# A change to a kernel

A Trainium2 kernel in raw Bass. Each change is traced through the code before it is run; then its result is given, and at the end why.

## The inputs

From the reference program:

~~~python
kernel_name = 'mk_sandwich_d1_jaxref_r4_da72ca'
_drawn_inputs = setup_inputs
def setup_inputs(seed: int=0):
    np.random.seed(seed)
    _w = jnp.asarray
    def _L0_attn_setup():
        import jax, jax.numpy as jnp
        import numpy as np
        DIM = 256
        DIM_HEAD = 64
        HEADS = DIM // DIM_HEAD
        B, N = (2, 512)
        LN_EPS = 1e-05
        RMS_EPS = 1e-08
        def _rmsnorm(x, gamma):
            d = x.shape[-1]
            norm = jnp.linalg.norm(x, axis=-1, keepdims=True) * d ** (-0.5)
            return x / jnp.maximum(norm, RMS_EPS) * gamma
        def _layernorm(x, gamma, beta):
            mu = jnp.mean(x, axis=-1, keepdims=True)
            var = jnp.var(x, axis=-1, keepdims=True)
            return (x - mu) * jax.lax.rsqrt(var + LN_EPS) * gamma + beta
        key = jax.random.key(seed)
        ks = jax.random.split(key, 8)
        s = DIM ** (-0.5)
        return {'x': jax.random.normal(ks[0], (B, N, DIM), dtype=jnp.float32), 'ln_gamma': jnp.ones((DIM,), jnp.float32), 'ln_beta': jnp.zeros((DIM,), jnp.float32), 'q_gamma': jnp.ones((DIM_HEAD,), jnp.float32), 'k_gamma': jnp.ones((DIM_HEAD,), jnp.float32), 'w_q': jax.random.normal(ks[1], (DIM, DIM), jnp.float32) * s, 'w_k': jax.random.normal(ks[2], (DIM, DIM), jnp.float32) * s, 'w_v': jax.random.normal(ks[3], (DIM, DIM), jnp.float32) * s, 'w_o': jax.random.normal(ks[4], (DIM, DIM), jnp.float32) * s, 'b_o': jnp.zeros((DIM,), jnp.float32)}
    _L0_attn_in = _L0_attn_setup()
    def _L0_ffn_setup():
        import jax, jax.numpy as jnp
        import numpy as np
        B, S, H, E = (2, 2048, 256, 8)
        SCALE = 0.5
        key = jax.random.key(seed)
        k1, k2 = jax.random.split(key)
        x = jax.random.normal(k1, (B, S, H), dtype=jnp.float32)
        gate_w = jax.random.normal(k2, (E, H), dtype=jnp.float32) * 0.02
        coeff = SCALE * (1.0 + 0.05 * jnp.arange(E, dtype=jnp.float32))
        expert_w = coeff[:, None, None] * jnp.eye(H, dtype=jnp.float32)
        return {'x': x, 'gate_w': gate_w, 'expert_w': expert_w}
    _L0_ffn_in = _L0_ffn_setup()
    _d = {'L0_attn_x': _L0_attn_in['x'], 'L0_attn_ln_gamma': _L0_attn_in['ln_gamma'], 'L0_attn_ln_beta': _L0_attn_in['ln_beta'], 'L0_attn_q_gamma': _L0_attn_in['q_gamma'], 'L0_attn_k_gamma': _L0_attn_in['k_gamma'], 'L0_attn_w_q': _L0_attn_in['w_q'], 'L0_attn_w_k': _L0_attn_in['w_k'], 'L0_attn_w_v': _L0_attn_in['w_v'], 'L0_attn_w_o': _L0_attn_in['w_o'], 'L0_attn_b_o': _L0_attn_in['b_o'], 'L0_ffn_gate_w': _L0_ffn_in['gate_w'], 'L0_ffn_expert_w': _L0_ffn_in['expert_w']}
    _x0 = _d['L0_attn_x']
    _d['L0_attn_x'] = jax.random.normal(jax.random.fold_in(jax.random.key(seed), 1), (2, 2048, 256), dtype=_x0.dtype)
    del _x0
    return _d
def setup_inputs(seed=0):
    import zlib
    import numpy as np
    out = dict(_drawn_inputs(seed))
    spreads = {'L0_attn_ln_gamma': (1.0, 0.2),
     'L0_attn_ln_beta': (0.0, 0.1),
     'L0_attn_q_gamma': (1.0, 0.2),
     'L0_attn_k_gamma': (1.0, 0.2),
     'L0_attn_b_o': (0.0, 0.1)}
    factors = {}
    for name, (base, spread) in spreads.items():
        noise = np.random.default_rng([zlib.crc32(name.encode()), seed]).standard_normal(out[name].shape)
        drawn = base * np.exp(spread * noise) if base else spread * noise
        out[name] = jnp.asarray(drawn.astype(out[name].dtype))
    for name, factor in factors.items():
        out[name] = (out[name] * factor).astype(out[name].dtype)
    return out
~~~

## The kernel

This version passes the check below. Parts that the changes do not touch are left out, as marked.

~~~python
import math
from contextlib import ExitStack
import concourse.bass as bass
from concourse import mybir
def build(nc, x, wqkvT, woT, weT, wgT, ln_gamma, ln_beta, q_gamma, k_gamma, b_o, out):
    f32, f32r, u32 = mybir.dt.float32, mybir.dt.float32r, mybir.dt.uint32
    f16, bf16 = mybir.dt.float16, mybir.dt.bfloat16
    ALU, ACT, AX = mybir.AluOpType, mybir.ActivationFunctionType, mybir.AxisListType
    P = 128
    NB, N, D = x.shape
    DH = q_gamma.shape[0]
    H = D // DH
# ... lines 13 to 16 left out
    NG = NT // TG
    QB = 1024
    NQB = N // QB
    QT = QB // P
# ... lines 21 to 33 left out
    NTOK = NB * N
# ... lines 35 to 45 left out
    DG = D + NE
    NP = NT // 2
    MS = NT + 2 * TG
    BY_POOL = (NB - 1) * NP
    with ExitStack() as ctx:
        def sb(name, shape, dt):
            return ctx.enter_context(nc.sbuf_tensor(name, shape, dt))
# ... lines 53 to 96 left out
        at = (NPR - IN_K) * 2 * RW
# ... lines 98 to 123 left out
        eps = sb("eps", [P, 2], f32)
# ... lines 125 to 129 left out
        qmD = sb("qmD", [H, H], f32)
        top, root2, quot = (sb(n, [P, H], f32) for n in ("top", "root2", "quot"))
        nbias = sb("nbias", [P, NQB, H], f32)
        rl = sb("rl", [P, 2, QT], f32)
        e_f2 = e_f32[:, 2 * QB:]
        dump = [e_f32[:, i * D:(i + 1) * D] for i in range(4)]
        def scratch(at, shape, rows=P):
            n = math.prod(shape)
            a = e_f2[0:rows, at:at + n]
            return a.rearrange("p (a b) -> p a b", b=shape[1]) if len(shape) == 2 else a
        MT = 2 * max(gb - ga for _, ga, gb in PASSES)
        gs, prank, pge, prow = (scratch(i * MT * NE, (MT, NE)) for i in range(4))
        pz, pdn, pon, pdd, pup = (scratch(4 * MT * NE + i * NE, (NE,)) for i in range(5))
        prowf = scratch(4 * MT * NE + 5 * NE, (MT,))
        LATE = NSL - 2 * EARLY
        MARKS = (len(PASSES) + 1) * NE
        v32 = v_mm[:, :, :].rearrange("p a c -> p (a c)").bitcast(f32)
        tcmp = v32[0:1, 0:LATE * MARKS].rearrange("p (a b) -> p a b", b=MARKS)
        tnew = v32[0:1, LATE * MARKS:LATE * MARKS + LATE]
        fcmp = sb("fcmp", [1, 2 * EARLY, NE], f32)
        fnew = sb("fnew", [1, 2 * EARLY], f32)
# ... lines 151 to 157 stand in the diff
        absent = e_x[:, :, :].rearrange("p s n -> p (s n)")[:, 0:2 * RW].bitcast(u32)
        zero8 = sb("zero8", [P, NE], f32)
        chunk_id = sb("chunk_id", [1, NSL], f32)
        cnt, chk, old, full = (sb(n, [P, 2, NE], f32) for n in ("cnt", "chk", "old", "full"))
        inc = sb("inc", [P, len(PASSES) + 2, NE], f32)
        rowat = sb("rowat", [P, NB * NT], u32)
        eoff = sb("eoff", [1, NSL], u32)
        usum, usd, urs = (sb(n, [P, 2, 2], f32) for n in ("usum", "usd", "urs"))
        banks = ctx.enter_context(nc.psum_tensor("banks", [P, 8 * BANK], f32))
        def bank(i, n=1):
            return banks[:, i * BANK:(i + n) * BANK]
        ps_S = [bank(2 * i, 2) for i in range(3)]
        ps_O = bank(6, 2).rearrange("p (b c) -> p b c", c=BANK)[:, :, 0:QT // 2 * (DH + 1)].rearrange(
            "p b (q c) -> p b q c", c=DH + 1)
        ps_T = bank(0, 2).rearrange("p (k c) -> p k c", k=KH)
        ps_QK = [bank(2), bank(3)]
        ps_V = [bank(4)[:, 0:D], bank(5)[:, 0:D]]
        ps_VG = [bank(4)[:, 0:DG], bank(5)[:, 0:DG]]
        ps_TQ = bank(6).bitcast(f16)[:, 0:H * P]
        ps_TK = bank(7).bitcast(f16)[:, 0:H * P]
        ps_TQK = bank(6, 2).bitcast(f16).rearrange("p (a c) -> p a c", a=2)[:, :, 0:H * P].rearrange("p a (h n) -> p a h n", h=H)
        ps_Y = [[bank(2 + i % 2 * 2 + t)[:, 0:DG] for t in range(2)] for i in range(NP)]
# ... lines 180 to 191 left out
        ps_gm = bank(5)[:, 0:NE]
        WSLOTS = NT // 2 // KH
        raw_we = x_all[:, 0:KH * WSLOTS, :].rearrange("p (k e) d -> p k e d", k=KH)
        raw_q = q_T[:, :].bitcast(f32)
        raw_wqkv = raw_q[:, 0:KH * 3 * D].rearrange("p (k n) -> p k n", k=KH)
        raw_wo = raw_q[:, KH * 3 * D:KH * 4 * D].rearrange("p (k n) -> p k n", k=KH)
        raw_wg = sb("raw_wg", [P, KH, NE], f32)
        CQ, CESC, CV, CIV = (c_[:, i:i + 1] for i in range(4))
        CESC2 = c_[:, 16:17]
        tmp = [c_[:, i:i + 1] for i in range(4, 16)]
        def sems(names):
            return [sem("s_" + n) for n in names.split()]
        s_x, s_small, s_wq, s_wo, s_we, s_init, s_sc = (sem("s_" + n) for n in "x small wq wo we init sc".split())
        s_rt = [sem(f"s_rt{i}") for i in range(NPR)]
        s_o = [sem(f"s_o{i}") for i in range(NOT)]
        s_wx = [sem(f"s_wx{i}") for i in range(NE // 2)]
        s_cast = [sem(f"s_cast{i}") for i in range(NHI)]
        s_kc = [sem(f"s_kc{i}") for i in range(NG)]
        s_id, s_ones, s_wf, s_qg, s_q2 = sems("id ones wf qg q2")
        s_xr, s_xw, s_tid, s_wI, s_wl2 = sems("xr xw tid wI wl2")
        s_prep, s_const, s_ws, s_woc, s_wgc, s_bc, s_wm, s_b2, s_bq, s_wl = sems("prep const ws woc wgc bc wm b2 bq wl")
# ... lines 213 to 219 stand in the diff
        s_prepA, s_wh, s_bh, s_wt, s_sd, s_yh, s_sq, s_vh, s_nr, s_hi, s_ke, s_mx = sems("prepA wh bh wt sd yh sq vh nr hi ke mx")
        s_E, s_EhA, s_ah, s_y2, s_r1, s_r2, s_xn, s_weh = sems("E EhA ah y2 r1 r2 xn weh")
        s_hh, s_us, s_ur, s_warm, s_baseA = sems("hh us ur warm baseA")
        s_prepP, s_T, s_P, s_T2, s_mxT, s_mxB = sems("prepP T P T2 mxT mxB")
        s_S, s_PV, s_T3, s_Y, s_R, s_TX, s_U, s_WT, s_WG = sems("S PV T3 Y R TX U WT WG")
        x_d = x.rearrange("b (t p) d -> p (b t) d", p=P)
        out_rows = out.rearrange("b n d -> (b n) d")
        rows_d = nc.dram_tensor("rows_d", (NSL * P, RW), f32).ap()
        def spread(ap, axis, n):
            ap = ap.unsqueeze(axis)
            shape = list(ap.shape)
            shape[axis] = n
            return ap.to_broadcast(shape)
        def means(n, count):
            return slice(n % MS, n % MS + count)
        def normal_done(engine, n):
            engine.wait_ge(s_xp, min(n, 2 * BY_POOL))
            if n > 2 * BY_POOL:
                engine.wait_ge(s_xn, n - 2 * BY_POOL)
        def tiles(q):
            return min(2, NPG - 2 * q)
# ... lines 241 to 248 left out
        def groups(body):
            for gi in range(NG):
                body(gi, first=gi == 0, last=gi == NG - 1)
# ... lines 252 to 269 left out
        def _(sp):
# ... lines 271 to 277 left out
            for gi in range(1, NG):
# ... lines 279 to 286 left out
            def turned_keys(b):
                for gi in range(NG):
# ... lines 289 to 301 left out
            for b in range(0, NB):
# ... lines 303 to 308 left out
                for gi in range(NG if b + 1 < NB else 0):
                    g = (b + 1) * NG + gi
                    normal_done(sp, (g - NG + 1) * TG)
# ... lines 312 to 314 left out
            for q in range(NPR):
                if q == 0:
                    sp.wait_ge(s_S, NB * ALL)
                    sp.wait_ge(s_sc, (NB - 1) * NT * 16)
                if q == EARLY:
                    sp.wait_ge(s_sc, NB * NT * 16)
# ... lines 321 to 324 left out
        def _(pool):
# ... lines 326 to 328 left out
            for i, v in enumerate((LN_EPS, LN_EPS ** 2)):
                pool.memset(eps[:, i:i + 1], v).then_inc(s_eps, 1)
# ... lines 331 to 349 left out
            pool.iota(tid[:, :], [[P, NB * NT]], base=0, channel_multiplier=1).then_inc(s_tid, 1)
# ... lines 351 to 368 left out
            def name_tokens(b, gi):
                pool.wait_ge(s_T3, b * NP + min(TG // 2 * (gi + 1) + 1, NP))
                own, n = slice(gi * TG, (gi + 1) * TG), (b * NG + gi) * TG
                pool.tensor_copy(x1_all[:, own, D], mv[:, means(n, TG), 0]).then_inc(s_mean, 1)
                pool.tensor_copy(x1_all[:, own, D + 2].bitcast(u32), tid[:, n:n + TG]).then_inc(s_tid, 1)
            def x1_normal(b, i):
                pr = b * NP + i
                pool.wait_ge(s_k2, pr + 1)
                for t in range(2):
                    n = 2 * pr + t
                    pool.tensor_scalar(x1_all[:, 2 * i + t, 0:D], x_all[:, 2 * i + t, :], mv[:, n % MS, 0:1], r2[:, i % 2, t:t + 1],
                                       ALU.subtract, ALU.mult).then_inc(s_xp, 1)
            def scatter_tile(b, i):
# ... lines 382 to 384 left out
                pool.wait_ge(s_tid, TIDS + b * NG + i // TG + 1)
                pool.wait_ge(s_mean, b * NG + i // TG + 1)
# ... lines 387 to 403 left out
            for b in range(0, NB):
                for gi in range(0, NG):
                    for t in range(TG):
                        n = (b * NG + gi) * TG + t
# ... lines 408 to 435 left out
                for gi in range(NG if b + 1 < NB else 0):
# ... lines 437 to 439 left out
                if b == NB - 1:
# ... lines 441 to 452 left out
        def _(act):
# ... lines 454 to 457 left out
            act.activation(warm[:, :], ones[:, 0:1], ACT.Sqrt).then_inc(s_prepA, 1)
            def prepare():
                act.wait_ge(s_wq, 16)
                act.activation(sq[1].rearrange("p (k d) -> p k d", k=KH), raw_wqkv[:, :, 2 * D:3 * D], ACT.Square,
                               accum_out=part[:, 0:1]).then_inc(s_prepA, 1)
                act.wait_ge(s_small, 128)
                act.activation(sq[0][:, 0:KH], gam[:, :], ACT.Square, accum_out=part[:, 1:2]).then_inc(s_prepA, 1)
                act.activation(sq[0][:, KH:2 * KH], bet[:, :], ACT.Square, accum_out=part[:, 2:3]).then_inc(s_prepA, 1)
                for k in range(KH):
                    act.activation(wqkv_h[:, k, 0:3 * D], raw_wqkv[:, k, :], ACT.Copy, scale=gam[:, k:k + 1]).then_inc(s_wh, 1)
# ... lines 468 to 473 left out
            def output_weight_sums():
                act.wait_ge(s_prep, 6)
                act.activation(tmp[7], tmp[6], ACT.Sqrt).then_inc(s_prepA, 1)
                act.wait_ge(s_wo, 16)
                for k in range(KH):
                    act.activation(sq[1][:, k * D:(k + 1) * D], raw_wo[:, k, :], ACT.Copy, accum_out=wosum[:, k:k + 1]).then_inc(s_woc, 1)
                act.activation(sq[0][0:3, 0:D], bo_row[:, :], ACT.Copy, accum_out=bsum[:, :]).then_inc(s_bc, 1)
# ... lines 481 to 498 left out
            def u_squares(q):
# ... lines 500 to 502 left out
                for t in range(tiles(q)):
                    act.activation(dump[q % 2 * 2 + t], ps_U[q % NU][:, t, :], ACT.Square, accum_out=usum[:, q % 2, t:t + 1]).then_inc(s_us, 1)
            def u_root(q):
# ... lines 506 to 508 left out
                act.activation(usd[:, q % 2, :], usum[:, q % 2, :], ACT.Sqrt, bias=eps[:, 0:1], scale=1.0 / D).then_inc(s_ur, 1)
            def second_base(q):
# ... lines 511 to 513 left out
                act.activation(ot[q % NOT][:, 1, :], rt[q][:, 1, 0:D], ACT.Identity, bias=rt[q][:, 1, D:D + 1],
                               scale=rt[q][:, 1, D + 1:D + 2]).then_inc(s_baseA, 1)
            for b in range(0, NB):
                def root(g):
                    act.wait_ge(s_eps, 2)
                    act.wait_ge(s_dve, g * LN_OPS + 2 * TG)
                    act.activation(sd[:, g % 3, :], mv[:, means(g * TG, TG), 1], ACT.Sqrt, bias=eps[:, 1:2], scale=1.0 + LN_EPS).then_inc(s_sd, 1)
                def high_y(g):
# ... lines 522 to 524 left out
                    if g // NG * NP > 0:
                        act.wait_ge(s_Y, g // NG * NP)
                    act.activation(y_both[g % 2][0][:, :, :], ps_T, ACT.Copy).then_inc(s_yh, 1)
                def squares(n, at, t):
                    act.wait_ge(s_P, n + 1)
                    if n - 1 > 0:
                        act.wait_ge(s_ss, n - 1)
                    if n == 0:
                        act.wait_ge(s_bc, 1)
                    if n == 1:
                        act.wait_ge(s_woc, KH)
                    act.activation(sq[t % 2], ps_QK[t % 2], ACT.Square).then_inc(s_sq, 1)
                    if n == 0:
                        act.wait_ge(s_cv, 2)
                    act.activation(v_mm[:, at * H:(at + 1) * H, 0:DH], ps_V[t % 2].rearrange("p (h d) -> p h d", h=H),
                                   ACT.Copy, scale=CV).then_inc(s_vh, 1)
                    act.activation(x_gate[:, at, :], ps_VG[t % 2][:, D:], ACT.Copy,
                                   scale=sd[:, n // TG % 3, t:t + 1]).then_inc(s_vh, 1)
                def group_normal(g, gi, half):
                    act.wait_ge(s_nf, g - g // NG)
                    act.wait_ge(s_T, g)
                    for t in range(half * TG // 2, (half + 1) * TG // 2):
                        act.activation(xhat[:, t, :], x_all[:, gi * TG + t, :], ACT.Identity, bias=off[:, t:t + 1],
                                       scale=rs[:, t:t + 1]).then_inc(s_xh, 1)
                def high_expert(w):
                    e, k = w // KH, w % KH
                    act.wait_ge(s_wm, 2 * w + 2)
                    act.activation(we_h[:, k, e * D:(e + 1) * D], raw_we[:, k, e % WSLOTS, :], ACT.Identity,
                                   bias=wmean[:, w:w + 1]).then_inc(s_weh, 1)
                def norms(n):
                    act.wait_ge(s_ss, n + 1)
                    act.activation(nr[:, :], ss[:, :], ACT.Sqrt, scale=1.0 / (DH * KSCALE ** 2)).then_inc(s_nr, 1)
                def high_qk(n, t):
                    qn, qs = qk_n[t % 2], qk_s[t % 2]
                    act.wait_ge(s_qg, n + 1)
                    if n - 1 > 0:
                        act.wait_ge(s_T2, n - 1)
                    hi = DH * swapped(n % NT)
                    act.activation(qs[:, :, hi:hi + DH], qn.rearrange("p (h d) -> p h d", d=DH), ACT.Copy).then_inc(s_hi, 1)
                def move_qk(n, at):
                    if n == 0:
                        act.wait_ge(s_wf, 2)
                    act.wait_ge(s_T2, n + 1)
                    a = 1 + swapped(at)
                    act.activation(qk_T[:, 0:a + 1:a, :].rearrange("p a (h n) -> p a h n", h=H)[:, :, :, at * P:(at + 1) * P],
                                   ps_TQK, ACT.Copy).then_inc(s_ke, 1)
                def move_k(n, at):
                    act.wait_ge(s_T2, n + 1)
                    act.activation(k_T[:, swapped(at), :].rearrange("p (h n) -> p h n", h=H)[:, :, at * P:(at + 1) * P],
                                   ps_TK.rearrange("p (h n) -> p h n", h=H), ACT.Copy).then_inc(s_ke, 1)
                def root_of_largest():
                    act.wait_ge(s_mxB, b * NQB + 1)
                    act.activation(top[:, :], ps_mB[0], ACT.Sqrt, scale=4.0).then_inc(s_mx, 1)
                def a_act(gi, first=False, last=False):
# ... lines 579 to 587 stand in the diff
                        if t == 2 and gi + 2 < NG:
                            root(g + 2)
                        if n == 0:
                            transposed_output_weights()
                        if n == 1:
                            gate_of_output()
                        if t == 2 and not last:
                            high_y(g + 1)
                        if not (first and t < 2):
                            move_qk(n - 2, at - 2)
                        if t == 0 and not last and n:
                            if first:
                                group_normal(g + 1, gi + 1, 0)
                            group_normal(g + 1, gi + 1, 1)
                        if t == TG - 1 and gi + 2 < NG:
                            group_normal(g + 2, gi + 2, 0)
                        if t == 1 and last:
                            root_of_largest()
                if b == 0:
                    root(0)
                    prepare()
# ... lines 609 to 611 left out
                    root(1)
                    group_normal(1, 1, 0)
                    group_normal(1, 1, 1)
                groups(a_act)
                end = b * NT + NT
                def exp_step(hh, h, k):
# ... lines 618 to 625 left out
                    act.activation(whole[s % ALL % NEF], ps_S[s % ALL % 3], ACT.Exp, bias=bias_of(h, k // NT), scale=CESC).then_inc(s_E, 1)
# ... lines 627 to 641 left out
                        if h == 0 and k == 1:
                            move_k(end - 1, NT - 1)
                        if expert_at(hh * STEPS + k - 5) is not None:
                            high_expert(expert_at(hh * STEPS + k - 5))
                if 2 * b > 0:
                    act.wait_ge(s_warm, 2 * b)
                act.activation(warm[:, :], ones[:, 0:1], ACT.Exp).then_inc(s_warm, 1)
                head_act(b, 0)
                for h in range(1, H):
                    head_act(b, h)
                def high_attention(i):
                    pr = b * NP + i
                    at = i % 2 * 2 * P
                    act.wait_ge(s_T3, pr + 1)
                    if pr - 3 > 0:
                        act.wait_ge(s_Y, pr - 3)
                    act.activation(y_both[i // 2 % 2][0][:, :, at:at + 2 * P].rearrange("p k (t c) -> p k t c", t=2), ps_T3[i % 2], ACT.Copy).then_inc(s_ah, 1)
                def y_squares(i):
                    pr = b * NP + i
                    if pr - 1 > 0:
                        act.wait_ge(s_r1, pr - 1)
# ... lines 663 to 676 stand in the diff
                        act.wait_ge(s_x1, 2 * pr + t + 1)
                        act.activation(x1_all[:, 2 * i + t, 0:D], x_all[:, 2 * i + t, :], ACT.Square, bias=mv[:, (2 * pr + t) % MS, 0:1],
                                       scale=-1.0, accum_out=x1_all[:, 2 * i + t, D + 1:D + 2]).then_inc(s_b1, 1)
                    act.wait_ge(s_b1, 2 * pr + 2)
                    dev = x1_all[:, 2 * i:2 * i + 2, D + 1]
                    act.activation(dev, dev, ACT.Sqrt, bias=eps[:, 0:1], scale=1.0 / D).then_inc(s_r2, 1)
                def x1_normal(i):
                    pr = b * NP + i
                    act.wait_ge(s_k1x, pr - BY_POOL + 1)
                    for t in range(2):
                        act.activation(x1_all[:, 2 * i + t, 0:D], x_all[:, 2 * i + t, :], ACT.Identity, bias=shift[:, i % 2, t:t + 1],
                                       scale=r2[:, i % 2, t:t + 1]).then_inc(s_xn, 1)
                high_attention(0)
                round_step((b + 1) * ALL - 1)
                high_attention(1)
                act.wait_ge(s_warm, 2 * b + 1)
# ... lines 693 to 702 stand in the diff
                        high_attention(i + 2)
                    if i >= 1:
                        x1_deviation(i - 1)
                    if b * NP + i - 2 >= BY_POOL:
                        x1_normal(i - 2)
                if b + 1 < NB:
                    x1_deviation(NP - 1)
                else:
                    x1_deviation(NP - 1)
                    x1_normal(NP - 2)
                    high_rows(0)
                    high_rows(1)
                    x1_normal(NP - 1)
            for q in range(NPR):
                if 0 < q < NPR - 1 and q + 1 != EARLY:
                    high_rows(q + 1)
                if act_bases(q):
                    second_base(q)
                u_squares(q)
                u_root(q)
                if q + 1 == EARLY:
                    high_rows(EARLY)
        @block.vector
        def _(dve):
# ... lines 727 to 828 left out
            for b in range(0, NB):
                def group_stats(g, gi, half):
                    dve.wait_ge(s_x, g * 16 + 16)
                    for t in range(half * TG // 2, (half + 1) * TG // 2):
                        dve.bn_stats(st[:, t, :], x_all[:, gi * TG + t, :]).then_inc(s_dve, 1)
                def group_aggregates(g):
                    dve.wait_ge(s_dve, g * LN_OPS + TG)
                    for t in range(TG):
                        dve.bn_aggr(mv[:, (g * TG + t) % MS, :], st[:, t, :]).then_inc(s_dve, 1)
                def whole_group_stats(g, gi):
                    group_stats(g, gi, 0)
                    group_stats(g, gi, 1)
                    group_aggregates(g)
                def group_normal(g, gi):
                    dve.wait_ge(s_sd, g + 1)
                    dve.reciprocal(rs[:, :], sd[:, g % 3, :]).then_inc(s_dve, 1)
                    dve.wait_ge(s_dve, g * LN_OPS + 2 * TG + 1)
                    if g > 0:
                        dve.wait_ge(s_T, g)
                    for t in range(TG):
                        dve.tensor_scalar(xhat[:, t, :], x_all[:, gi * TG + t, :],
                                          mv[:, (g * TG + t) % MS, 0:1], rs[:, t:t + 1], ALU.subtract, ALU.mult).then_inc(s_xh, 1)
# ... lines 851 to 884 left out
                    qs = qk_s[t % 2]
                    hi = DH * swapped(at)
                    lo = DH - hi
                    dve.tensor_tensor(qs[:, :, lo:lo + DH], qk_n[t % 2].rearrange("p (h d) -> p h d", d=DH),
                                      qs[:, :, hi:hi + DH], ALU.subtract).then_inc(s_lo, 1)
                    dve.wait_ge(s_q2, n + 1)
                    dve.tensor_reduce(qn2[:, at:at + 1, :].rearrange("p o h -> p (o h)"),
                                      q_sq[:, :].rearrange("p (h d) -> p h d", d=DH), AX.X, ALU.add).then_inc(s_qs, 1)
                def expert_mean(w):
                    e, k = w // KH, w % KH
                    dve.wait_ge(s_wI, w + 1)
                    dve.tensor_reduce(wesum[:, w:w + 1], raw_we[:, k, e % WSLOTS, :], AX.X, ALU.add).then_inc(s_wm, 1)
                    dve.wait_ge(s_wm, 2 * w + 1)
                    dve.tensor_scalar(wmean[:, w:w + 1], wesum[:, w:w + 1], -1.0 / D, None, ALU.mult).then_inc(s_wm, 1)
                def low_expert(w):
                    e, k = w // KH, w % KH
                    cols = slice(e * D, (e + 1) * D)
                    dve.wait_ge(s_weh, w + 1)
                    dve.scalar_tensor_tensor(out=we_l[:, k, cols], in0=raw_we[:, k, e % WSLOTS, :], scalar=wmean[:, w:w + 1],
                                             in1=we_h[:, k, cols].bitcast(f32), op0=ALU.add, op1=ALU.subtract).then_inc(s_wl2, 1)
                def a_dve(gi, first=False, last=False):
# ... lines 906 to 913 stand in the diff
                        if n < 2:
                            normal_qk(n, t)
                        if t < 2 and gi + 2 < NG:
                            group_stats(g + 2, gi + 2, t)
                        if t == 1 and gi + 2 < NG:
                            group_aggregates(g + 2)
                        if n >= 2:
                            normal_qk(n, t)
                        if first and t == 0:
                            for p, (pb, ga, gb) in enumerate(PASSES):
                                if pb == b - 1 and gb == NP:
                                    page(p)
                        if n == 1:
                            gate_of_output()
                        if not (first and t < 1):
                            low_qk(n - 1, at - 1, t - 1)
                        if t == 2 and not last:
                            low_y(g + 1)
                        if t == 2 and gi + 2 < NG:
                            normal_factors(g + 2)
                        if gi == NG - 2 and t == 3:
# ... lines 935 to 937 left out
                        if last and t == 2:
                            bias(0)
# ... lines 940 to 953 left out
                def root_of_largest(qb):
# ... lines 955 to 961 left out
                    dve.tensor_tensor(root2[:, :], root2[:, :], quot[:, :], ALU.add).then_inc(s_rsum, 1)
                def bias(qb):
                    if qb == 0:
                        if b == 0:
                            dve.tensor_scalar(CESC2, tmp[3], -0.5, None, ALU.mult).then_inc(s_rsum, 1)
                            dve.wait_ge(s_rsum, 1)
                        dve.wait_ge(s_mx, b + 1)
                        dve.tensor_scalar(nbias[:, 0, :], top[:, :], CESC2, TOP, ALU.mult, ALU.add).then_inc(s_nb, 1)
                    else:
                        dve.wait_ge(s_rsum, b + 2)
# ... lines 972 to 976 left out
                if b == 0:
                    whole_group_stats(0, 0)
                    group_normal(0, 0)
# ... lines 980 to 982 left out
                    whole_group_stats(1, 1)
# ... lines 984 to 995 left out
                def parts(hh, h, k):
# ... lines 997 to 1006 left out
                    elif dve_casts(s):
                        dve.wait_ge(s_EhD, casts(dve_casts, s))
# ... lines 1009 to 1011 left out
                def round_step(s):
# ... lines 1013 to 1017 left out
                    dve.tensor_copy(high[s % ALL % NHI], whole[s % ALL % NEF]).then_inc(s_EhD, 1)
# ... lines 1019 to 1040 left out
                def low_attention(i):
                    pr = b * NP + i
                    at = i % 2 * 2 * P
                    hi, lo = y_both[i // 2 % 2]
                    dve.wait_ge(s_ah, pr + 1)
                    dve.tensor_tensor(lo[:, :, at:at + 2 * P].rearrange("p k (t c) -> p k t c", t=2), ps_T3[i % 2],
                                      hi[:, :, at:at + 2 * P].rearrange("p k (t c) -> p k t c", t=2).bitcast(f32), ALU.subtract).then_inc(s_al, 1)
                def head_dve(b, h):
                    hh = b * H + h
                    for k in range(STEPS):
                        if k % NT == OUT and k >= NT:
                            move_out(h, k // NT - 1)
                        if k == OUT and h:
                            move_out(h - 1, NQB - 1)
                        if h == H - 1 and k == STEPS - 2:
                            low_attention(0)
                        if expert_at(hh * STEPS + k + 1) is not None:
                            expert_mean(expert_at(hh * STEPS + k + 1))
                        if expert_at(hh * STEPS + k - 5) is not None:
                            low_expert(expert_at(hh * STEPS + k - 5))
                        parts(hh, h, k)
                        if h == 0 and k == 0:
                            round_step(b * ALL + FIRST_BY_DVE)
                            largest_out(1)
                        if h == 0 and k == 4:
                            root_of_largest(1)
                            bias(1)
                        if b == NB - 1 and h == 1 and k == NT // 2:
                            first_pages()
# ... lines 1070 to 1075 stand in the diff
                    dve.reciprocal(rs1[:, i % 2, :], sd1[:, i % 2, :]).then_inc(s_k1, 1)
                    dve.wait_ge(s_k1, pr + 1)
                def residual(i):
                    pr = b * NP + i
                    if pr == 0:
                        dve.wait_ge(s_xw, KH * WSLOTS * 16)
                    if 2 * i == XT:
                        dve.wait_ge(s_xr, (b + 1) * (NEF - 4) * 16)
                    for t in range(2):
                        dve.scalar_tensor_tensor(out=x_all[:, 2 * i + t, :], in0=ps_Y[i][t][:, 0:D],
                                                 scalar=rs1[:, i % 2, t:t + 1], in1=x_all[:, 2 * i + t, :], op0=ALU.mult, op1=ALU.add).then_inc(s_x1, 1)
                def gate_scores(i):
                    at = 2 * (i - max(ga for pb, ga, gb in PASSES if pb == b and ga <= i))
                    for t in range(2):
                        dve.scalar_tensor_tensor(out=gs[:, at + t, :], in0=ps_Y[i][t][:, D:], scalar=rs1[:, i % 2, t:t + 1],
                                                 in1=x_gate[:, 2 * i + t, :], op0=ALU.mult, op1=ALU.add).then_inc(s_gs, 1)
                def x1_factors(i):
                    pr = b * NP + i
                    dve.wait_ge(s_r2, pr + 1)
                    if 2 * (pr - 1) > 0:
                        normal_done(dve, 2 * (pr - 1))
                    dve.reciprocal(r2[:, i % 2, :], x1_all[:, 2 * i:2 * i + 2, D + 1]).then_inc(s_k2, 1)
                    if pr >= BY_POOL:
                        dve.wait_ge(s_k2, pr + 1)
                        dve.scalar_tensor_tensor(out=shift[:, i % 2, :], in0=mv[:, means(2 * pr, 2), 0], scalar=-1.0, in1=r2[:, i % 2, :],
                                                 op0=ALU.mult, op1=ALU.mult).then_inc(s_k1x, 1)
# ... lines 1102 to 1150 left out
                    dve.wait_ge(s_pg, n + 9)
                    dve.tensor_tensor(pdd[:, :], pon[:, :], o0, ALU.subtract).then_inc(s_pg, 1)
                    dve.wait_ge(s_pg, n + 10)
                    dve.tensor_tensor(g_, g_, spread(pdd[:, :], 1, nt), ALU.mult).then_inc(s_pg, 1)
                    dve.scalar_tensor_tensor(out=pup[:, :], in0=pdn[:, :], scalar=0.0, in1=pdd[:, :], op0=ALU.is_gt, op1=ALU.mult).then_inc(s_pg, 1)
                    dve.wait_ge(s_pg, n + 11)
                    dve.tensor_tensor(g_, g_, spread(o0, 1, nt), ALU.add).then_inc(s_pg, 1)
                    dve.wait_ge(s_pg, n + 12)
                    dve.tensor_tensor(o1, o0, pup[:, :], ALU.add).then_inc(s_pg, 1)
                    dve.wait_ge(s_pg, n + 13)
                    dve.scalar_tensor_tensor(out=w_, in0=g_, scalar=float(P), in1=r_, op0=ALU.mult, op1=ALU.add).then_inc(s_pg, 1)
                    dve.wait_ge(s_pg, n + 15)
                    dve.tensor_tensor(w_, w_, hot[:, 0:nt, :], ALU.mult).then_inc(s_pg, 1)
                    dve.wait_ge(s_pg, n + 16)
                    dve.tensor_reduce(prowf[:, 0:nt], w_, AX.X, ALU.add).then_inc(s_pg, 1)
                    dve.wait_ge(s_pg, n + 17)
                    dve.tensor_copy(rowat[:, b * NT + ga * 2:b * NT + gb * 2], prowf[:, 0:nt]).then_inc(s_pg, 1)
                def passes(wanted, i):
                    for p, (pb, ga, gb) in enumerate(PASSES):
                        if pb == b and gb == i + 1:
                            wanted(p)
# ... lines 1172 to 1179 stand in the diff
                        passes(choose, i)
                        residual(i)
# ... lines 1182 to 1204 stand in the diff
            base(0)
            low_rows(1)
            base(1)
            finish(0)
            table_marks()
            low_rows(2)
            base(2)
            finish(1)
            table_sums()
            low_rows(3)
            base(3)
            finish(2)
            table_offsets()
            finish(3)
            low_rows(EARLY)
            base(EARLY)
            for q in range(EARLY, NPR):
                if EARLY < q < EARLY + 3:
                    base(q)
                    finish(q - 1)
                if q + 1 < NPR:
# ... lines 1226 to 1231 left out
        def _(pe):
# ... lines 1233 to 1317 left out
            def keep_running(count):
                for _ in range(count):
                    pe.matmul(bank(7).rearrange("p (a b) -> p a b", b=P), ident16[:, :], spread(ident16[:, :], 1, BANK // P),
                              start=True, stop=True)
            def rows_T(q):
                pe.wait_ge(s_rt[q], 16)
                if q < 2:
                    pe.wait_ge(s_al, NB * NP - 1 + q)
# ... lines 1326 to 1335 left out
            def expert(q, first):
                pe.wait_ge(s_hl, q + 1)
                if q < NU:
                    pe.wait_ge(s_x1, NB * NT - 2 + q // 2 * 2)
                if 2 * (q - NU + 1) > 0:
                    pe.wait_ge(s_fin, 2 * (q - NU + 1))
                for t, w in enumerate(first):
# ... lines 1343 to 1345 left out
            for b in range(0, NB):
# ... lines 1347 to 1351 left out
                def a_pe(gi, first=False, last=False):
                    g = b * NG + gi
                    for t in range(TG):
# ... lines 1355 to 1365 left out
                        if t == 1 and first and b:
                            keep_running(12)
# ... lines 1368 to 1373 left out
                        if not (first and t < 1) and not (last and t == TG - 1):
# ... lines 1375 to 1394 left out
                pe.wait_ge(s_ys, b * NG + 1)
# ... lines 1396 to 1441 left out
                def pv(hh, h, k):
# ... lines 1443 to 1446 left out
                    for q in range(QT):
                        first = j == 0 and q % (QT // 2) == 0
                        if first:
# ... lines 1450 to 1453 left out
                        pe.matmul(o, high[s % ALL % NHI][:, at], v[:, 0:DH + 1], start=first, stop=False, skip_group_check=True)
# ... lines 1455 to 1526 left out
                def project_attention(i):
                    pe.wait_ge(s_al, b * NP + i + 1)
                    if 2 * (b * NP + i - 1) > 0:
                        pe.wait_ge(s_gs if b + 1 < NB else s_x1, 2 * (b * NP + i - 1))
                    for t in range(2):
                        ins = products(ps_Y[i][t], three(i % 2 * 2 + t, wo_h, wo_l, 0, DG, *y_both[i // 2 % 2]) + [(ones3[:, :], bo3[:, :])])
                    ins.then_inc(s_Y, 1)
# ... lines 1534 to 1544 left out
                    ins.then_inc(s_R, 1)
                def passes(i):
                    for p, (pb, ga, gb) in enumerate(PASSES):
                        if pb == b and gb == i + 1:
                            ranks(p)
                pe.wait_ge(s_E, (b * H + H) * STEPS - 1)
                attention_T(0)
                attention_T(1)
                for k in range(STEPS - LAG, STEPS):
                    if k == STEPS - 2:
                        pe.wait_ge(s_E, (b * H + H) * STEPS)
                        project_attention(0)
                    pv(b * H + H - 1, H - 1, k)
                for i in range(NP):
                    if i:
                        project_attention(i)
                    if i + 2 < NP:
                        attention_T(i + 2)
                    elif b == NB - 1:
                        rows_T(i + 2 - NP)
                    if b == NB - 1 and i == NP - 1:
                        keep_running(8)
# ... lines 1567 to 1573 stand in the diff
                    passes(NP - 1)
                    keep_running(8)
            pe.wait_ge(s_weh, NE * KH)
            pe.wait_ge(s_wl2, NE * KH)
            pe.wait_ge(s_fir, 5)
            for q in range(NPR):
                if q == EARLY:
                    rows_T(q)
                if 0 < q < NPR - 1 and q + 1 != EARLY:
                    rows_T(q + 1)
                if q == EARLY:
                    keep_running(3)
                    pe.wait_ge(s_tab, 5)
                if q % AHEAD == 0:
                    loaded = offsets(q)
                expert(q, loaded[q % AHEAD * 2:q % AHEAD * 2 + tiles(q)])
                if q < NPR - 1:
                    keep_running(2)
def kernel(**inputs):
    import numpy as np
    import concourse.bacc as bacc
    from concourse.bass_utils import run_bass_kernel_spmd
# ... lines 1596 to 1617 left out
~~~

## The check

Each version is built for the chip and then run in the instruction-level simulator with its race detector on. The run must end, and the outputs must be finite and agree with the reference within bounds. A version can fail by a data race, a semaphore race, a deadlock, NaN or inf, wrong values, a read of memory that it has not written, or a refusal by the build. The simulator fills memory that was never written with NaN and refuses most reads of bytes that still belong to an earlier tile.

## Change 1, to the kernel above

~~~diff
--- before.py
+++ after.py
@@ -151,7 +151,9 @@
         gm = sb("gm", [P, MT], f32)
         hot = sb("hot", [P, MT, NE], f16)
         rank = sb("rank", [P, NE], f32)
-        vsum, sd1, rs1 = (sb(n, [P, 2, 2], f32) for n in ("vsum", "sd1", "rs1"))
+        sd1, rs1 = (sb(n, [P, 2, 2], f32) for n in ("sd1", "rs1"))
+        ymv = sb("ymv", [P, 2, 2, 2], f32)
+        yst = sb("yst", [P, 6], f32)
         r2, shift = (sb(n, [P, 2, 2], f32) for n in ("r2", "shift"))
         ones16, before16 = (sb(n, [P, P], f16) for n in ("ones16", "before16"))
         tid = sb("tid", [P, NB * NT], u32)
@@ -213,7 +215,7 @@
         s_dve, s_dq, s_eps, s_xh, s_ys, s_ss, s_qkn, s_lo, s_vl, s_qe, s_qs, s_mxD, s_nb = sems("dve dq eps xh ys ss qkn lo vl qe qs mxD nb")
         s_ful, s_fir, s_cv = sems("ful fir cv")
         s_nf = sem("s_nf")
-        s_xp, s_mean, s_k1x, s_rsum, s_EhD = sems("xp mean k1x rsum EhD")
+        s_xp, s_mean, s_k1x, s_rsum, s_EhD, s_yv = sems("xp mean k1x rsum EhD yv")
         s_El, s_Oev, s_root = sems("El Oev root")
         s_rl, s_al, s_k1, s_x1, s_b1, s_k2, s_base, s_gs, s_hot, s_pg, s_tab = sems("rl al k1 x1 b1 k2 base gs hot pg tab")
         s_hl, s_uk, s_fin = sems("hl uk fin")
@@ -579,9 +581,9 @@
                     g = b * NG + gi
                     for t in range(TG):
                         n, at = g * TG + t, gi * TG + t
+                        squares(n, at, t)
                         if first and t == 0 and b:
                             root(g + 1)
-                        squares(n, at, t)
                         if not (first and t < 1):
                             high_qk(n - 1, t - 1)
                         norms(n)
@@ -663,14 +665,17 @@
                     act.wait_ge(s_Y, pr + 1)
                     if i == 0:
                         act.wait_ge(s_El, (b + 1) * ALL - 1)
-                    for t in range(2):
-                        act.activation(dump[i % 2 * 2 + t], ps_Y[i][t][:, 0:D], ACT.Square, accum_out=vsum[:, i % 2, t:t + 1]).then_inc(s_y2, 1)
+                    for t in range(2 if b == NB - 1 else 1):
+                        act.activation(dump[i % 2 * 2 + t], ps_Y[i][t][:, 0:D], ACT.Square, scale=D ** -0.5,
+                                       accum_out=ymv[:, i % 2, t, 1:2]).then_inc(s_y2, 1)
                 def y_root(i):
                     pr = b * NP + i
-                    act.wait_ge(s_y2, 2 * pr + 2)
+                    act.wait_ge(s_y2, pr + 1 + (i + 1 if b == NB - 1 else 0))
+                    if b < NB - 1:
+                        act.wait_ge(s_yv, 2 * pr + 2)
                     if pr - 1 > 0:
                         act.wait_ge(s_k1, pr - 1)
-                    act.activation(sd1[:, i % 2, :], vsum[:, i % 2, :], ACT.Sqrt, bias=eps[:, 0:1], scale=1.0 / D).then_inc(s_r1, 1)
+                    act.activation(sd1[:, i % 2, :], ymv[:, i % 2, :, 1], ACT.Sqrt, bias=eps[:, 0:1]).then_inc(s_r1, 1)
                 def x1_deviation(i):
                     pr = b * NP + i
                     for t in range(2):
@@ -693,10 +698,10 @@
                 act.activation(warm[:, :], ones[:, 0:1], ACT.Sqrt).then_inc(s_warm, 1)
                 act.wait_ge(s_S, (b * H + H) * STEPS)
                 for i in range(NP):
+                    if i == NP - 2 and b + 1 < NB:
+                        root((b + 1) * NG)
                     y_squares(i)
                     y_root(i)
-                    if i == NP - 2 and b + 1 < NB:
-                        root((b + 1) * NG)
                     if i == NP - 1 and b + 1 < NB:
                         high_y((b + 1) * NG)
                     if i + 2 < NP:
@@ -906,8 +911,6 @@
                     g = b * NG + gi
                     for t in range(TG):
                         n, at = g * TG + t, gi * TG + t
-                        if first and t == 0 and b:
-                            whole_group_stats(g + 1, gi + 1)
                         sums(n, at, t)
                         if first and t == 0 and b:
                             normal_factors(g + 1)
@@ -1070,6 +1073,12 @@
                 head_dve(b, 0)
                 for h in range(1, H):
                     head_dve(b, h)
+                def y_variance(i):
+                    pr = b * NP + i
+                    dve.wait_ge(s_Y, pr + 1)
+                    dve.bn_stats(yst[:, :], ps_Y[i][1][:, 0:D]).then_inc(s_yv, 1)
+                    dve.wait_ge(s_yv, 2 * pr + 1)
+                    dve.bn_aggr(ymv[:, i % 2, 1, :], yst[:, :]).then_inc(s_yv, 1)
                 def output_scale(i):
                     pr = b * NP + i
                     dve.wait_ge(s_r1, pr + 1)
@@ -1172,8 +1181,12 @@
                 dve.wait_ge(s_tid, TIDS)
                 low_attention(1)
                 for i in range(NP):
+                    if b < NB - 1:
+                        y_variance(i)
                     if i + 2 < NP:
                         low_attention(i + 2)
+                    if i == NP - 3 and b + 1 < NB:
+                        whole_group_stats((b + 1) * NG, 0)
                     output_scale(i)
                     if b == NB - 1:
                         gate_scores(i)
@@ -1182,23 +1195,20 @@
                     else:
                         residual(i)
                         gate_scores(i)
-                    if i == NP - 2 and b + 1 < NB:
-                        group_normal((b + 1) * NG, 0)
-                    if i == NP - 3 and b + 1 < NB:
-                        whole_group_stats((b + 1) * NG, 0)
                     if i == NP - 1 and b + 1 < NB:
                         low_y((b + 1) * NG)
                     if i == 0:
                         move_out(H - 1, NQB - 1)
-                    late = 1 if b == NB - 1 else 2
-                    if i >= late:
-                        x1_factors(i - late)
+                    if i >= 1:
+                        x1_factors(i - 1)
+                    if i == NP - 3 and b + 1 < NB:
+                        group_normal((b + 1) * NG, 0)
                     if b + 1 < NB:
                         passes(choose, i)
                     else:
                         passes(page, i)
                 if b + 1 < NB:
-                    x1_factors(NP - 2)
+                    whole_group_stats((b + 1) * NG + 1, 1)
                 else:
                     low_rows(0)
                 x1_factors(NP - 1)
@@ -1567,7 +1577,7 @@
                     passes(i - 1)
                 if b + 1 < NB:
                     pe.wait_ge(s_al, b * NP + NP)
-                    keep_running(10)
+                    keep_running(2)
                     group_T((b + 1) * NG)
                     keep_running(10)
                 else:
~~~

### Trace

1. The hunks in order:
   - `vsum` goes; `ymv` [P,2,2,2] (32 B per partition) and `yst` [P,6] (24 B) arrive. Net growth is 40 B.
   - Semaphore `s_yv` is added.
   - In `a_act`, `squares(n, at, t)` moves ahead of `root(g + 1)`.
   - `y_squares` takes one tile (t=0) outside the last batch, scaled by `D ** -0.5`, into `ymv`. `y_root` has new counts and reads `ymv[:, i % 2, :, 1]`.
   - `root((b + 1) * NG)` moves before `y_squares` of trip NP-2.
   - `a_dve` loses `whole_group_stats(g + 1, gi + 1)`.
   - New `y_variance` reads bank `ps_Y[i][1]` on VectorE.
   - In the tail loop, the statistics come before `output_scale`, `group_normal` moves to trip NP-3, `x1_factors` lags by one everywhere, and group 5's statistics follow the loop.
   - PE's `keep_running(10)` becomes 2.

2. Sizes: x is 2×2048×256, so NB=2, D=256, NT=16. NP=8, and `swapped`, `TG - 1` and the step structure fit TG=4, NG=4, MS=24, BY_POOL=8. LN_OPS must be 9: four `bn_stats`, four `bn_aggr` and one reciprocal increment `s_dve`.

3. `s_y2` counts. Batch 0 gives one increment per trip: trip 0 waits 1, trip 4 waits 5, trip 7 waits 8. Batch 1 gives two: trip 0 has pr=8 and waits 8+1+1=10=8+2; trip 4 has pr=12 and waits 12+1+5=18=8+10; trip 7 waits 15+1+8=24. All match. `s_yv` gets two per pair on VectorE only, and `y_root` waits `2 * pr + 2`: 2, 10, 16. In batch 1 neither side uses it. Both semaphores have one incrementing engine.

4. Does `y_root` read every byte as written? In batch 0, `[...,0,1]` comes from ACT's accumulator and `[...,1,1]` from `bn_aggr`, whose two outputs fill `ymv[:, i % 2, 1, :]`. Both completions are awaited. In batch 1 both come from ACT. Inside `y_variance`, `dve.wait_ge(s_yv, 2 * pr + 1)` stands between `bn_stats` and `bn_aggr`. The Trainium skill's VectorE page says a same-engine read after write needs such a wait, and it is there.

5. Reuse of `yst` and `ymv`. `bn_stats` of pair i+1 follows `output_scale(i)`, which waits `s_r1` at pr+1; that root waited for `s_yv` 2pr+2, so `bn_aggr` had finished. For `ymv` slot i%2, the reader is `y_root(i-2)`. VectorE has passed `s_r1` for it, and ACT has `act.wait_ge(s_r1, pr - 1)`. At pr=8, ACT overwrites a word that `bn_aggr(6)` wrote; ACT had already waited for `s_yv` 14. No open access.

6. Is variance the same quantity as the old mean square? Only if y has zero mean over the 256 columns. `x1_deviation` uses `mv`'s mean of the old x as the mean of x+y·rs1, and `name_tokens` stores that mean too. The passing kernel therefore already relies on zero-mean y. The squared scale gives 1/256 per term, so `scale=1.0 / D` can go. eps stays as bias. The values agree to rounding.

7. PSUM banks. ps_Y[i] lies in banks 2,3 for even i and 4,5 for odd. ACT now reads tile 0's bank while VectorE reads tile 1's: different banks, so no collision by the Trainium skill's PSUM page. VectorE's later reads of bank t=0 in `residual` follow `s_r1`, hence ACT's square. In batch 0 PE reuses the pair after `s_gs` reaches 2·(pr-1), issued after the reads of pair i-2; in batch 1 it waits for `s_x1` instead. `bn_stats` from PSUM has one tensor input and fp32 read, which is legal.

8. Statistics order. On `s_dve`, group 4 contributes 8, then its reciprocal 1, then group 5's 8, then `normal_factors(5)`. In the new order group 4's statistics are in trip 5 before `output_scale`, `group_normal(4)` is later in trip 5, and group 5's statistics come after the loop; `normal_factors(5)` stays in `a_dve`. The waits 36+4=40, 44, 45, 49 and 53 are met in sequence. `st` is rewritten only after the wait for 45. `mv` slots are 16–19 and 20–23, none of which batch 0 uses, so Pool's means 0–15 survive.

9. Can group 4's statistics wait for ever? They need `s_x` at 80. SP's load needs `normal_done` of 4, so pairs 0 and 1 by Pool, which needs `s_k2` 2, from `x1_factors(1)` in trip 2. Group 5 needs pairs 0–3, with factors issued by trip 4. Lines 312 to 314 of SP are left out; the printed wait shows no dependence on a later pair.

10. Can `group_normal(4)` in VectorE trip 5 close a cycle? It waits `s_sd` 5, from `root(4)` at the start of ACT trip 6. ACT trip 5 needs `y_variance(5)` (already issued), `high_attention(7)` and `x1_deviation(4)` (residual 4, earlier trip). `high_attention(7)` needs PE's `attention_T(7)` after `project_attention(5)`, which needs `s_gs` 8 from trip 3 and `s_al` from `low_attention(5)` in trip 3. `root(4)` needs `s_dve` 44, issued at the head of trip 5. Nothing ACT needs sits behind the wait. `s_T` at 4 is batch 0's transposes.

11. Trip by trip, `y_variance(i)` waits `s_Y`; PE's projection needs `low_attention(i)` from trip i-2 and `gate_scores(i-2)`. It also stands before `low_attention(i+2)`, whose `s_ah` comes after `y_root(i)` on ACT, so the order is the right one. `x1_factors(i-1)` needs `x1_deviation(i-1)` in ACT trip i, which needs only residual i-1. Trip 7: ACT's `high_y(4)` needs PE's `group_T(4)`, whose normalized rows were issued in trip 5, and `s_Y` 8. `low_y(4)` then `x1_factors(6)` follow.

12. Coverage of factors in batch 0: trips 1–7 give pairs 0–6, and the line after the loop gives 7, each once. `normal_done(dve, 2 * (pr - 1))` protects the two-slot `r2`. In batch 1 the lag was already one.

13. Batch 1 start: `squares(16)` precedes `root(5)` on ACT; VectorE runs `sums(16)` then `normal_factors(5)`, which needs that root. `root(5)` needs `s_dve` 53, issued before `a_dve`. The order is consistent. `squares(16)` reads `sd[:, 1, :]` from `root(4)`, behind `s_P` 17, itself downstream of `s_sd` 5.

14. `keep_running(2)` drops only filler matmuls in bank 7, with no semaphore.

15. Forecast: no fault is found. The riskiest access is `ymv` shared by two engines, closed by `act.wait_ge(s_yv, 2 * pr + 2)` and the `s_r1` waits; next is the earlier `group_normal`, which step 10 clears. The residual doubt is in unprinted waits.

Verdict before the run: it passes the check (chance of passing: 86 in 100).

### Result

The version passed the check.

## Why change 1 passed

A near version deadlocked:

~~~text
DeadlockException: Deadlock detected!
simulate(): machine quiescent with 15 timeline(s) still parked — deadlock:
  Core 0: DVE waits for ACT, ACT waits for DVE.
  Core 0: DVE is stuck at I-4520 (Reciprocal, kernel.py:849): s_sd (Sem212) is 4 and must be >= 5. ACT I-2397 (Activation, kernel.py:522) would add 1, but comes 3 instructions after I-2393, where ACT is stuck; 3 more instructions would add to it.
  Core 0: ACT is stuck at I-2393 (Even
~~~

From that version to this one:

~~~diff
--- before.py
+++ after.py
@@ -699,8 +699,8 @@
                 act.wait_ge(s_S, (b * H + H) * STEPS)
                 for i in range(NP):
+                    if i == NP - 2 and b + 1 < NB:
+                        root((b + 1) * NG)
                     y_squares(i)
                     y_root(i)
-                    if i == NP - 2 and b + 1 < NB:
-                        root((b + 1) * NG)
                     if i == NP - 1 and b + 1 < NB:
                         high_y((b + 1) * NG)
~~~

The near version broke by a cycle between ACT and DVE in batch 0's tail, because `group_normal` moved to DVE trip 5. Its first instruction waits on `dve.wait_ge(s_sd, g + 1)`, here 5, and only `root(4)` raises `s_sd` to 5. On DVE, `y_variance(6)` comes after that wait, in trip 6. On ACT, `y_root(6)` waits for `s_yv` at 2·6+2 = 14, which `y_variance(6)` supplies.

So `root(4)` must precede `y_root(6)` on ACT. This version issues `root((b + 1) * NG)` before `y_squares(i)` when `i == NP - 2`. Everything ACT needs up to there is issued on DVE before the wait, including `whole_group_stats`, which brings `s_dve` to 44.

The near version keeps `root` after `y_root`. Its message matches: DVE sits at I-4520, a Reciprocal, with `s_sd` 4 and 5 needed; the Activation I-2397 that would add 1 comes after I-2393, where ACT is stuck. The message is cut off before naming ACT's semaphore; `s_yv` at 14 in `y_root(6)` follows from the code: the message says that ACT waits for DVE, and of the waits in `y_squares(6)` and `y_root(6)` DVE raises only `s_yv` and `s_k1`, while `s_k1` at 5 is met by `output_scale(4)` in DVE trip 4.

The rule comes from the code and the message: an in-order engine must issue an increment before any wait whose fulfilment lies behind the consumer of that increment.

On a chip. No chip run of this version is shown, and a pass in the simulator leaves that open.

The trace in hindsight. Step 10 decided it: it placed `root(4)` at the start of ACT trip 6 and showed that nothing ACT needs before it lies behind DVE's wait for `s_sd` 5. Step 11 followed the remaining `s_yv` and `s_Y` waits. Step 9 left the unprinted SP lines open, and step 6 inferred a zero-mean y from `x1_deviation`, with the centring lines unprinted. The pass settles both for the simulator's run. The trace did not say that the move of `root` is what breaks the cycle through `y_root(6)`; its ordering argument nevertheless covers it.

To carry over. When work on one engine is moved earlier and waits for another engine's result, list what the producing engine must pass before that result, and check that none of it is issued behind the moved wait.
